# A change to a kernel

A Trainium2 kernel in raw Bass. Each change is traced through the code before it is run; then its result is given, and at the end why.

## The inputs

The reference program's inputs, by name, type and shape:

~~~text
L0_attn_hidden_states: float32 [2, 512, 512]
L0_attn_qkv_w: float32 [512, 1536]
L0_attn_qkv_b: float32 [1536]
L0_attn_out_w: float32 [512, 512]
L0_attn_out_b: float32 [512]
L0_ffn_W_gate: float32 [1376, 512]
L0_ffn_W_up: float32 [1376, 512]
L0_ffn_W_down: float32 [512, 1376]
L1_attn_Win: float32 [64, 512]
L1_attn_bin: float32 [64]
L1_attn_ln1_w: float32 [4, 64]
L1_attn_ln1_b: float32 [4, 64]
L1_attn_phz_re: float32 [4, 64]
L1_attn_phz_im: float32 [4, 64]
L1_attn_lc_re: float32 [4, 64]
L1_attn_lc_im: float32 [4, 64]
L1_attn_sc_lin: float32 [4, 64]
L1_attn_ln2_w: float32 [4, 64]
L1_attn_ln2_b: float32 [4, 64]
L1_attn_W1: float32 [4, 256, 64]
L1_attn_b1: float32 [4, 256]
L1_attn_W2: float32 [4, 64, 256]
L1_attn_b2: float32 [4, 64]
L1_attn_lnl_w: float32 [64]
L1_attn_lnl_b: float32 [64]
L1_attn_Wout: float32 [512, 64]
L1_attn_bout: float32 [512]
L1_ffn_w_gate: float32 [8, 170, 64]
L1_ffn_w_up: float32 [8, 170, 64]
L1_ffn_w_down: float32 [8, 64, 170]
~~~

## The kernel

This version passes the check below. Parts that the changes do not touch are left out, as marked.

~~~python
import numpy as np
import concourse.bass as bass
from concourse import mybir
f32 = mybir.dt.float32
f32r = mybir.dt.float32r
bf16 = mybir.dt.bfloat16
ALU = mybir.AluOpType
ACT = mybir.ActivationFunctionType
AX = mybir.AxisListType
P = 128
B, S, E, H = 2, 512, 512, 32
D = E // H
NT = S // P
KC = E // P
FC = 11
GROUPS = 8
PAIRS = 16
# ... lines 18 to 32 left out
S_BANKS = [[(0, 3, 0)], [(0, 2, 0), (0, 0, 384)], [(0, 1, 0), (1, 1, 256)], [(1, 3, 0)], [(1, 2, 0), (1, 0, 384)]]
T_BANKS = [[(0, 0, 0), (0, 0, 1), (0, 0, 2), (0, 0, 3)], [(0, 1, 1), (0, 1, 2), (0, 1, 3), (0, 3, 3)],
# ... lines 35 to 42 stand in the diff
    if kt == 2:
        return 2 * 512 + 256 * hh
    return (3 * hh + (kt > 0)) * 512 + (384 if kt == 3 else 0)
def triple_slot(k):
    return k * 5 * PAIRS // TRIPLES
# ... lines 48 to 51 left out
def down_in(s):
    f = s - (5 * PAIRS + 1)
    return f if 0 <= f < FC else None
def score_in(s):
    return (s // 5, s % 5) if s < 5 * PAIRS else None
def turn_in(s):
    j = s // 5 - 1
    return (j, s % 5) if 0 <= j < PAIRS else None
def stack_in(s):
    j, i = s // 5, s % 5
    return (j // 2 + 1, i) if j % 2 == 1 and i < 4 and j // 2 + 1 < GROUPS else None
def pv_in(s):
    j, i = s // 5, s % 5
# ... lines 65 to 75 stand in the diff
        if ctx_in(s) is not None:
            at["ctx", ctx_in(s)] = len(at)
        if stack_in(s):
# ... lines 79 to 86 stand in the diff
assert TURNS % 2 == 0
U_QKV, U_FFN, U_DOWN, U_OUT = 0, 12, 12 + 2 * FC, 12 + 3 * FC
UNITS = U_OUT + KC
RAW, SPLIT = 4, 5
W_GATE, W_UP, W_DOWN = range(3)
FLAT = OCT * H8 * C1 // P
HCOLS = FC * P
# ... lines 94 to 125 left out
    take(len(items))
    return seq
# ... lines 128 to 138 stand in the diff
        if offset is None:
            offset = at[0]
            at[0] += (size + 31) // 32 * 32
        return nc.alloc_sbuf_tensor_at(name, shape, dt, offset=BASE + offset)
# ... lines 143 to 151 left out
    out_bias = sb("out_bias", [P, E], f32)
# ... lines 153 to 164 left out
    X = sb("X", [P, NT, E], f32)
# ... lines 166 to 172 left out
    CN = sb("CN", [P, NT, E], f32)
    o_stack = at[0]
# ... lines 175 to 178 left out
    o_pt = at[0]
# ... lines 180 to 189 left out
    sS = sb("sS", [P, 512], f32)
# ... lines 191 to 194 left out
    rstd = sb("rstd", [P, NT], f32)
# ... lines 196 to 203 stand in the diff
    hsh = [sb(f"hsh{n}", [P, S], f32r, offset=o_stack + 4096 * n) for n in range(2)]
    hsl = [sb(f"hsl{n}", [P, S], f32r, offset=o_stack + 4096 * n + 2048) for n in range(2)]
    CTh = sb("CTh", [P, KC, S], f32r, offset=o_p)
    CTl = sb("CTl", [P, KC, S], f32r, offset=o_p + 8192)
# ... lines 208 to 213 left out
    TU = sb("TU", [P, KC, HCOLS], f32r, offset=o_qk + 22528)
    TD = sb("TD", [P, FC, E], f32r, offset=o_h)
    H1 = sb("H1", [P, FC, S], f32, offset=o_pt)
    w1T = sb("w1T", [P, DEPTH, F1], f32, offset=o_pt + 22528)
    w2T = sb("w2T", [P, DEPTH, 2, C1], f32, offset=o_pt + 22528 + 4096)
# ... lines 219 to 224 left out
    woT = sb("woT", [P, E], f32, offset=o_bias)
    bout = sb("bout", [P, E], f32, offset=o_bias + 2048)
    sel = sb("sel", [8, NT, P], f32, offset=o_bias + 4096)
# ... lines 228 to 230 left out
    xn_last = sb("xn_last", [P, NT, E], f32, offset=o_work)
# ... lines 232 to 238 left out
    winH = sb("winH", [P, KC, 192], f32r, offset=o_h + 3072)
# ... lines 240 to 246 stand in the diff
    tr = [bank(f"tr{n}") for n in range(2)]
# ... lines 248 to 254 stand in the diff
    t1, ab1 = st_, wk12b
# ... lines 256 to 261 left out
    x2_stored = sem("x2_stored")
    raw_in = [sem(f"raw_in{n}") for n in range(RAW)]
    hi_done = sem("hi_done")
    unit_ready = sem("unit_ready")
# ... lines 266 to 272 left out
    turned = sem("turned")
    tr_free = [sem(f"tr_free{n}") for n in range(2)]
# ... lines 275 to 292 left out
    ct_hi = sem("ct_hi")
    o_ready = sem("o_ready")
    s_out = sem("s_out")
    dtanh = sem("dtanh")
    comb = sem("comb")
# ... lines 298 to 307 left out
    small1_in = sem("small1_in")
    x20_in = sem("x20_in")
    xb_in = sem("xb_in")
    arranged = sem("arranged")
    out_used = sem("out_used")
# ... lines 313 to 316 left out
    tu_in = sem("tu_in")
# ... lines 318 to 355 left out
    s1_free = sem("s1_free")
# ... lines 357 to 363 stand in the diff
    def block_of(w, i, k, rows, width):
        return (0 if SIGN[i, k] > 0 else P * FLAT) + (i ^ k) * rows * width
    def arrangement():
        out = []
        for w in (W_GATE, W_UP, W_DOWN):
            rows, width = (C1, H8) if w != W_DOWN else (H8, C1)
            pitch = OCT * width if w == W_DOWN else HCOLS
            for i in range(OCT):
                for k in range(0, OCT, 2):
                    o0, o1 = (block_of(w, i, k + x, rows, width) for x in range(2))
                    src = bass.AP(tensor=tern_d[w].tensor, offset=o0, ap=[[width, rows], [o1 - o0, 2], [1, width]])
                    dst = bass.AP(tensor=arr_d[w].tensor, offset=i * rows * pitch + k * width,
# ... lines 376 to 388 left out
    def unit_free(n):
# ... lines 390 to 392 left out
        if u < U_DOWN:
            return f_ready, FU * b + 12 + u - U_FFN + 1
        if u < U_OUT:
            return down_used, FC * b + u - U_DOWN + 1
        return out_used, KC * b + u - U_OUT + 1
    def hi_by_act(n):
# ... lines 399 to 408 stand in the diff
        @block.sync
        def _(sp):
            for dst, src in ((ident[:, :], A["ident"]), (rope[:, :, :, :], A["rope"]),
                             (tb[:, 0:2 * P], A["mask"])):
                sp.dma_start(dst, src).then_inc(const_in, 16)
            sp.dma_start(qkv_bias[:, :], qkvb_d.partition_broadcast(P)).then_inc(const_in, 16)
            sp.dma_start(out_bias[:, :], outb_d.partition_broadcast(P)).then_inc(const_in, 16)
            copies = list(ARRANGE)
            sp.dma_start(X[:, :, :], x_d[0].rearrange("t p e -> p t e")).then_inc(x_in, 16)
            for b in range(B):
                for u in range(UNITS):
                    n = b * UNITS + u
                    if n >= RAW:
                        sp.wait_ge(unit_ready, n - RAW + 1)
                    sp.dma_start(raw[n % RAW][:, :], w_d[u]).then_inc(raw_in[n % RAW], 16)
                    if b == 0 and u == RAW - 1:
                        for w in range(3):
                            sp.dma_start(wc[w][:, :], A["tern_w"][w]).then_inc(wc_in, 16)
                        for dst, src in ((centre_m[:, :], A["centre"]), (seq_mean[:, :], A["seq_mean"]), (vec[:, :], A["vec"]),
                                         (b1v[:, :], A["b1v"])):
                            sp.dma_start(dst, src).then_inc(small_in, 16)
                    if b == 0 and U_FFN + 4 <= u < U_DOWN:
                        if u == U_FFN + 4:
                            sp.wait_ge(tern_stored, 96)
                        for _ in range(6):
                            if copies:
                                sp.dma_start(*copies.pop(0)).then_inc(arranged, 16)
                    if b == 1 and u == 8:
                        sp.wait_ge(comb, 3 * NT)
                        sp.dma_start(x2_d[0].rearrange("t p e -> p t e"), X[:, :, :]).then_inc(x2_stored, 16)
                    if b == 1 and u == U_FFN:
                        sp.wait_ge(x2_stored, 16)
# ... lines 441 to 451 stand in the diff
                b, i = divmod(t, NT)
                sp.wait_ge(fin, 3 * (t + 1))
                sp.dma_start(out[b, i], X2[b][:, i, :]).then_inc(out_stored, 16)
            sp.wait_ge(out_stored, 16 * B * NT)
        @block.gpsimd
        def _(pool):
            nc.gpsimd.memset(half[:, :], -0.5).then_inc(ones_set, 1)
            nc.gpsimd.memset(V[:, :, :], 1.0).then_inc(ones_set, 1)
            def split(n):
                if not hi_by_act(n):
                    pool.wait_ge(raw_in[n % RAW], 16 * (n // RAW + 1))
                    if n >= SPLIT:
                        pool.wait_ge(*unit_free(n - SPLIT))
                    nc.gpsimd.tensor_scalar(Wh[n % SPLIT][:, :], raw[n % RAW][:, :], 1.0, 0.0, ALU.mult, ALU.add).then_inc(hi_done, 1)
                pool.wait_ge(hi_done, n + 1)
                nc.gpsimd.tensor_tensor(Wl[n % SPLIT][:, :], raw[n % RAW][:, :], F32(Wh[n % SPLIT][:, :]),
                                        ALU.subtract).then_inc(unit_ready, 1)
# ... lines 469 to 478 left out
            def stack(b, g):
                for t in range(2):
# ... lines 481 to 487 stand in the diff
                    nc.gpsimd.tensor_scalar(hi, src, 1.0, 0.0, ALU.mult, ALU.add).then_inc(ts_hi, 1)
                    pool.wait_ge(ts_hi, n + 1)
                    nc.gpsimd.tensor_tensor(lo, src, F32(hi), ALU.subtract).then_inc(ts_ready, 1)
            def polar():
                mult, add, sub = ALU.mult, ALU.add, ALU.subtract
# ... lines 493 to 517 left out
            def norm_rstd(k):
                pool.wait_ge(mv_ready, NT * (k + 1))
                nc.gpsimd.tensor_scalar(vep[:, :], mv[:, :, 1], EPS, 1.0, ALU.add, ALU.mult).then_inc(eps_added, 1)
                pool.wait_ge(eps_added, k + 1)
                nc.gpsimd.tensor_tensor(rstd[:, :], vep[:, :], half[:, 0:NT], ALU.pow).then_inc(rstd_ready, 1)
            pool.wait_ge(ones_set, 2)
            norm_rstd(0)
            for b in range(B):
                u0 = UNITS * b
# ... lines 527 to 534 left out
                stack(b, 0)
                done = 13
                for j in range(PAIRS):
                    if j % 2 == 0 and j // 2 + 1 < GROUPS:
                        stack(b, j // 2 + 1)
                    upto = min(U_DOWN, U_FFN + (2 * FC * (j + 2) + PAIRS - 1) // PAIRS)
                    for n in range(done, upto):
# ... lines 542 to 554 stand in the diff
                    pool.wait_ge(h_ready1, 1 + 2 * (l - 2) + 1)
                nc.gpsimd.tensor_scalar(TAB[l % 2][:, :, 0], ph[:, 4:6, l], 1.0, 0.0, mult, add).then_inc(tab_step, 1)
            def table_double(l, e):
# ... lines 558 to 561 left out
                nc.gpsimd.tensor_scalar(tabB[:, :, 0:m], T[:, :, 0:m], T[:, 1, m - 1:m], 1.0, mult, mult).then_inc(tab_step, 1)
# ... lines 563 to 569 stand in the diff
            pool.wait_ge(wout_in, 16)
            nc.gpsimd.tensor_scalar(winH[:, :, :], winR[:, :, :], 1.0, 0.0, mult, add).then_inc(win_hi, 1)
# ... lines 572 to 576 left out
            for n_step, step in enumerate(STEPS1):
# ... lines 578 to 589 left out
                elif step[0] == "norm":
                    norm_rstd(3)
                elif step[0] == "var":
# ... lines 593 to 595 left out
                elif step[0] == "centre" and step[1] % 2 == 1 and step[1] // 2 + 2 < DEPTH:
                    l = step[1] // 2 + 2
                    todo += [(l, -1)] + [(l, e) for e in range(9)]
# ... lines 599 to 605 stand in the diff
                    m = nc.tensor.transpose(tr[n % 2][:, c * P:(c + 1) * P], src, ident[:, :])
                m.then_inc(turned, 1)
            def passes(acc, lh, ll, rh, rl, first, last):
                nc.tensor.matmul(acc, lh, rh, start=first, stop=False)
                nc.tensor.matmul(acc, ll, rh, start=False, stop=False)
                return nc.tensor.matmul(acc, lh, rl, start=False, stop=last)
            def unit(b, u):
                n = UNITS * b + u
                return Wh[n % SPLIT], Wl[n % SPLIT]
            def stack_turn(b, g, i):
                t, p = divmod(i, 2)
                pe.wait_ge(ts_ready, 2 * (GROUPS * b + g) + t + 1)
# ... lines 618 to 626 left out
            nc.tensor.matmul(cx[:, 0:3], V[:, 0, 0:P], asum[:, :], start=True, stop=True).then_inc(tot_ready, 1)
            def norm_turn(k):
                pe.wait_ge(xn_ready, NT * (k + 1))
                for kc in range(KC):
                    n = norm_use(k, kc)
                    if n >= 2:
                        pe.wait_ge(tr_free[n % 2], n // 2)
                    for t in range(NT):
                        m = nc.tensor.transpose(tr[n % 2][:, t * P:(t + 1) * P], NORM[k][1][:, t, kc * P:(kc + 1) * P], ident[:, :])
                    m.then_inc(turned, 1)
            norm_turn(0)
            for b in range(B):
                f0 = FU * b
                for t in range(3):
                    for i in range(NT):
                        n = 4 * t + i
                        if n >= 2:
                            pe.wait_ge(f_free, f0 + n - 1)
# ... lines 645 to 651 stand in the diff
                            if n == 0:
                                pe.wait_ge(*copied(b, ("xn", kc)))
                            wh, wl = unit(b, U_QKV + 4 * t + kc)
                            c = slice(i * P, (i + 1) * P)
# ... lines 656 to 661 stand in the diff
                    if score_in(s):
                        j, i = score_in(s)
# ... lines 664 to 671 stand in the diff
                        if n >= 3:
# ... lines 673 to 677 left out
                    if ctx_in(s) is not None:
                        g = ctx_in(s)
                        pe.wait_ge(cu_ready, GROUPS * b + g + 1)
                        turn(b, ("ctx", g), [CU[:, t * P:(t + 1) * P] for t in range(NT)])
                    for triple in triples_in(s):
                        w, kc = divmod(triple, KC)
                        if kc == 0:
                            pe.wait_ge(unit_ready, UNITS * b + U_FFN + w + 1)
                            pe.wait_ge(f_free, f0 + 12 + w - 1)
                        wh, wl = unit(b, U_FFN + w)
                        c = slice(kc * P, (kc + 1) * P)
                        m = passes(fb[w % 2][:, :], wh[:, c], wl[:, c], XNh[:, kc, :], XNl[:, kc, :], kc == 0, kc == KC - 1)
                        if kc == KC - 1:
                            m.then_inc(f_ready, 1)
                    if score_in(s) and s % 5 == 2:
                        pe.wait_ge(s_half, PAIRS * b + j + 1)
# ... lines 694 to 699 stand in the diff
                        pe.wait_ge(unit_ready, UNITS * b + U_DOWN + f + 1)
                        if f == 0:
                            pe.wait_ge(s_free, 5 * PAIRS * (b + 1))
                            pe.wait_ge(f_free, f0 + FU)
                        wh, wl = unit(b, U_DOWN + f)
                        for t in range(NT):
# ... lines 706 to 711 stand in the diff
                        turn(b, ("p", j, i), [PR[j % 2][:, hh, p_off(qt) + kt * P:p_off(qt) + kt * P + P] for hh, kt, qt in T_BANKS[i]])
                    if pv_in(s) and pv_in(s)[1] < NT:
                        g, kt = pv_in(s)
                        gp = PAIRS * b + 2 * g
                        if kt == 0:
                            for x in range(5):
                                pe.wait_ge(*copied(b, ("p", 2 * g + 1, x)))
                            pe.wait_ge(f_free, f0 + 12)
                            if GROUPS * b + g:
                                pe.wait_ge(cu_ready, GROUPS * b + g)
                        for h in range(4):
                            c = t_col(h % 2, kt)
                            m = nc.tensor.matmul(cx[32 * h:32 * h + 32, kt * P:S], V[:, kt, (4 * g + h) * 32:(4 * g + h + 1) * 32],
                                                 PT[(gp + h // 2) % 3][:, c:c + S - kt * P], start=kt == 0, stop=kt == NT - 1,
# ... lines 726 to 756 stand in the diff
                    if u >= 2:
                        pe.wait_ge(g1_free, u - 1)
# ... lines 759 to 765 stand in the diff
                        for x in range(2):
                            last = norm_use(B + b, 2 + x)
                            pe.wait_ge(tr_free[last % 2], last // 2 + 1)
                T, (xh, xl) = (TG, TU)[mm], XN1[b]
                for kc in range(2 * halfway, 2 * halfway + 2):
                    lhs = T[:, kc, f * P:(f + 1) * P]
                    nc.tensor.matmul(fb[mm][:, :], lhs, xh[:, kc, :], start=kc == 0, stop=False)
# ... lines 773 to 787 left out
            for step in STEPS1:
                kind = step[0]
                if kind == "item":
                    it = step[2]
                    if it[0] == "hid":
                        hidden_item(step[1], *it[1:])
# ... lines 794 to 799 stand in the diff
                    pe.wait_ge(comb, 3 * NT * B)
                    for x in range(2):
                        last = norm_use(3, 2 + x)
                        pe.wait_ge(tr_free[last % 2], last // 2 + 1)
                    for b in range(B):
                        cols = slice(64 * (1 - b), 64 * (1 - b) + P)
# ... lines 806 to 820 left out
                elif kind == "rsT":
                    q = step[1]
                    pe.wait_ge(rs_ready, q + 1)
                    nc.tensor.transpose(tr[1][0:8, P:2 * P], rs1[:, :], ident[:, :]).then_inc(rst_ready, 1)
                elif kind == "spread":
                    q = step[1]
                    pe.wait_ge(rt_ready, q + 1)
                    if q == 0:
                        pe.wait_ge(small1_in, 80)
# ... lines 830 to 855 left out
            for t in range(B * NT):
# ... lines 857 to 859 left out
                rows = slice(64 * b, 64 * b + 64)
                nc.tensor.matmul(sc[t % 2][:, :], y2[rows, i * P:(i + 1) * P], woT[rows, :], start=True, stop=True).then_inc(s1_free, 1)
        @block.scalar
        def _(act):
            def copy_out(n, dst):
                act.wait_ge(turned, n + 1)
# ... lines 866 to 872 stand in the diff
                    act.dma_start(F32(T[:, kc, :]), arr_d[w][kc * P:(kc + 1) * P, :]).then_inc(done, 16)
# ... lines 874 to 876 left out
            def norm_hi(k):
                for kc in range(KC):
                    copy_out(norm_use(k, kc), NORM[k][2][0][:, kc, :]).then_inc(xh_ready, 1)
            def split_hi(n):
                act.wait_ge(raw_in[n % RAW], 16 * (n // RAW + 1))
                if n >= SPLIT:
                    act.wait_ge(*unit_free(n - SPLIT))
                act.wait_ge(hi_done, n)
                nc.scalar.activation(Wh[n % SPLIT][:, :], raw[n % RAW][:, :], ACT.Copy).then_inc(hi_done, 1)
            norm_hi(0)
            split_hi(0)
            for b in range(B):
# ... lines 889 to 892 left out
                if b == 0:
                    act.wait_ge(tern_ready, 6)
                    for w in range(3):
                        for x, src in enumerate((wp[w], wm[w])):
                            act.dma_start(tern_d[w][x].rearrange("(p n) -> p n", p=P), F32(src[:, :])).then_inc(tern_stored, 16)
                    act.wait_ge(tern_stored, 96)
                for s in range(SLOTS):
                    if score_in(s):
# ... lines 901 to 907 stand in the diff
                            e = nc.scalar.activation(PR[j % 2][:, hh, p_off(qt):p_off(qt) + w], sc[n % 3][:, c:c + w], ACT.Exp,
                                                     bias=nm[:, j % 2, S_COL[i] + x:S_COL[i] + x + 1], scale=-1.0)
                        e.then_inc(s_free, 1)
                    for w in ffn_units_after(s):
                        if w % 2 == 0:
# ... lines 913 to 917 left out
                                act.wait_ge(mask_ready, 2)
# ... lines 919 to 926 stand in the diff
                        nc.scalar.activation(hsh[f % 2][:, :], HT[:, f, :], ACT.Copy).then_inc(hs_hi, 1)
                    for u in range(U_DOWN, UNITS):
                        if s == DOWN_HI[u - U_DOWN]:
                            split_hi(UNITS * b + u)
                    if turn_in(s) and turn_in(s)[1] in T_BY_ACT:
                        j, i = turn_in(s)
# ... lines 933 to 966 stand in the diff
                    if x == 0:
                        act.wait_ge(*hidden(b, 2 * FC - 2))
# ... lines 969 to 983 stand in the diff
                    _, n, it = step
                    if it[0] == "hid" and it[3] == 0 and it[4] == 1:
# ... lines 986 to 991 left out
                        nc.scalar.activation(t1[:, :], fb[0][:, :], ACT.Tanh, scale=scales[:, 0:1]).then_inc(t1_ready, 1)
# ... lines 993 to 1009 left out
                elif kind == "turn":
                    act.wait_ge(out_used, KC * B)
# ... lines 1012 to 1017 left out
                elif kind == "rsT":
                    q = step[1]
                    act.wait_ge(rst_ready, q + 1)
                    nc.scalar.activation(rT[:, :], tr[1][0:8, P:2 * P], ACT.Copy).then_inc(rt_ready, 1)
# ... lines 1022 to 1040 left out
        def _(dve):
            def minus_hi(n, dst, hi):
# ... lines 1043 to 1049 stand in the diff
            nc.vector.tensor_copy(maskL[:, :], tb[:, 0:P]).then_inc(mask_ready, 1)
            nc.vector.tensor_copy(maskR[:, :], tb[:, P:2 * P]).then_inc(mask_ready, 1)
            def norm_stats(k):
                if k in (1, 2):
                    dve.wait_ge(xb_in, 16 * k)
                elif k == 0:
                    dve.wait_ge(x_in, 16)
                if k:
                    dve.wait_ge(xn_ready, NT * k)
                for t in range(NT):
                    nc.vector.bn_stats(stat[:, t, :], NORM[k][0][:, t, :]).then_inc(stats, 1)
                for t in range(NT):
                    dve.wait_ge(stats, NT * k + t + 1)
                    nc.vector.bn_aggr(mv[:, t, :], stat[:, t, :]).then_inc(mv_ready, 1)
            def norm_rows(k):
                dve.wait_ge(mv_ready, NT * (k + 1))
                dve.wait_ge(rstd_ready, k + 1)
                for t in range(NT):
                    nc.vector.tensor_scalar(NORM[k][1][:, t, :], NORM[k][0][:, t, :], mv[:, t, 0:1], rstd[:, t:t + 1],
                                            ALU.subtract, ALU.mult).then_inc(xn_ready, 1)
            def norm_lo(k):
                for kc in range(KC):
                    dve.wait_ge(xh_ready, KC * k + kc + 1)
                    minus_hi(norm_use(k, kc), NORM[k][2][1][:, kc, :], NORM[k][2][0][:, kc, :])
# ... lines 1074 to 1076 left out
            for b in range(B):
                if b == 0:
                    dve.wait_ge(tot_ready, 1)
                    mean = 1.0 / (OCT * H8 * C1)
                    nc.vector.tensor_scalar(theta[:, 0, :], cx[:, 0:3], mean, 0.5, ALU.mult, ALU.mult).then_inc(theta_ready, 1)
                    nc.vector.tensor_scalar(theta[:, 1, :], cx[:, 0:3], mean, -0.5, ALU.mult, ALU.mult).then_inc(theta_ready, 1)
# ... lines 1083 to 1087 left out
                for t in range(3):
                    for i in range(NT):
# ... lines 1090 to 1099 left out
                        if t == 2:
                            if b == 0 and i == 0:
                                dve.wait_ge(ones_set, 2)
                            nc.vector.tensor_tensor(V[:, i, :].rearrange("p (h c) -> p h c", c=32)[:, :, 0:D],
                                                    acc.rearrange("p (h d) -> p h d", d=D), bias.rearrange("p (h d) -> p h d", d=D),
                                                    ALU.add).then_inc(f_free, 1)
# ... lines 1106 to 1108 left out
                        nc.vector.tensor_tensor(rx[r % 2][:, :], acc, bias, ALU.add).then_inc(f_free, 1)
# ... lines 1110 to 1119 left out
                        nc.vector.tensor_tensor(QK[t][:, :, i, :], r1[r % 2][:, :].rearrange("p (g c) -> p g c", c=64),
                                                r2[:, :].rearrange("p (g c) -> p g c", c=64), ALU.add).then_inc(qk_ready, 1)
                for i in (1, 3):
                    stack_out(b, 0, i)
                for s in range(SLOTS):
                    if score_in(s):
# ... lines 1126 to 1129 left out
                        if i == 2:
                            m = nc.vector.tensor_reduce(nm[:, j % 2, col:col + 2], sc[n % 3][:, :].rearrange("p (a c) -> p a c", a=2),
                                                        AX.X, ALU.min)
                        else:
                            for x, (hh, qt, c) in enumerate(S_BANKS[i]):
                                m = nc.vector.tensor_reduce(nm[:, j % 2, col + x:col + x + 1], sc[n % 3][:, c:c + P * (qt + 1)],
                                                            AX.X, ALU.min)
# ... lines 1137 to 1143 stand in the diff
                            dve.wait_ge(*copied(b, ("ctx", g - 1)))
                        nc.vector.reciprocal(rinv[:, :], c3[:, :, D]).then_inc(rinv_ready, 1)
                        dve.wait_ge(rinv_ready, GROUPS * b + g + 1)
                        nc.vector.tensor_tensor(CN[:, :, g * 64:(g + 1) * 64].rearrange("p t (h d) -> p t h d", d=D),
                                                c3[:, :, 0:D].rearrange("p (t h) d -> p t h d", t=NT),
                                                rinv[:, :].rearrange("p (t h) -> p t h", t=NT).unsqueeze(3).broadcast_to([P, NT, 4, D]),
                                                ALU.mult).then_inc(tr_free[n % 2], 1)
                    for w in ffn_units_after(s):
                        n = FC * b + w // 2
                        dve.wait_ge(f_ready, FU * b + 12 + w + 1)
                        if w % 2 == 0:
# ... lines 1155 to 1157 left out
                            nc.vector.scalar_tensor_tensor(out=ab[:, :], in0=tb[:, :], scalar=1.0, in1=fb[0][:, :],
                                                           op0=ALU.add, op1=ALU.mult).then_inc(f_free, 1)
                        else:
                            dve.wait_ge(*hidden(b, w - 1))
                            nc.vector.tensor_tensor(HT[:, w // 2, :], ab[:, :], fb[1][:, :], ALU.mult)\
# ... lines 1163 to 1170 stand in the diff
                        j, i = turn_in(s)
                        gp = PAIRS * b + j
                        if i == 1 and gp == 0:
# ... lines 1174 to 1197 stand in the diff
                    dve.wait_ge(comb, 3 * n + 1)
                    dve.wait_ge(s_out, n + 1)
                    nc.vector.tensor_tensor(ab[:, :], ab[:, :], sS[:, :], ALU.mult).then_inc(comb, 1)
# ... lines 1201 to 1210 stand in the diff
                ins.then_inc(conv_step, 1)
                dve.wait_ge(conv_step, steps[0])
            dve.wait_ge(comb, 3 * NT * B)
# ... lines 1214 to 1219 left out
            def normed(q):
                dve.wait_ge(rb_ready, q + 1)
                dve.wait_ge(ds_ready, q + 1)
                nc.vector.tensor_tensor(y_[:, :], dS[:, :], tr[0][:, :], ALU.mult).then_inc(y_ready, 1)
                dve.wait_ge(y_ready, q + 1)
            for step in STEPS1:
                kind = step[0]
                if kind == "item":
                    _, n, it = step
                    if it[0] == "hid" and it[4] == 1:
# ... lines 1230 to 1232 left out
                        if mm == 0:
# ... lines 1234 to 1236 left out
                            nc.vector.scalar_tensor_tensor(out=ab1[:, :], in0=t1[:, :], scalar=1.0, in1=fb[0][:, :],
                                                           op0=ALU.add, op1=ALU.mult).then_inc(g1_free, 1)
                        else:
# ... lines 1240 to 1242 left out
                            nc.vector.tensor_tensor(H1[:, f, :], ab1[:, :], fb[1][:, :], ALU.mult).then_inc(g1_free, 1)
# ... lines 1244 to 1359 left out
        for kc in range(KC):
# ... lines 1361 to 1392 left out
def kernel(**inputs):
# ... lines 1394 to 1397 left out
    A = {name: nc.dram_tensor(name, a.shape, mybir.dt.from_np(a.dtype), kind="ExternalInput").ap() for name, a in arrays.items()}
# ... lines 1399 to 1402 left out
~~~

## The check

Each version is built for the chip and then run in the instruction-level simulator with its race detector on. The run must end, and the outputs must be finite and agree with the reference within bounds. A version can fail by a data race, a semaphore race, a deadlock, NaN or inf, wrong values, a read of memory that it has not written, or a refusal by the build. The simulator fills memory that was never written with NaN and refuses most reads of bytes that still belong to an earlier tile.

## Change 1, to the kernel above

~~~diff
--- before.py
+++ after.py
@@ -35,8 +35,10 @@
            [(0, 2, 2), (0, 2, 3), (1, 2, 2), (1, 2, 3)],
            [(1, 0, 0), (1, 0, 1), (1, 0, 2), (1, 0, 3)], [(1, 1, 1), (1, 1, 2), (1, 1, 3), (1, 3, 3)]]
 T_BY_ACT = (0, 2, 3)
-SLOTS = 5 * (PAIRS + 3)
+SLOTS = 5 * PAIRS + FC + 1
 TRIPLES = 2 * FC * KC
+LAST_DOWN = 5 * PAIRS + FC
+NORM_STATS, NORM_ROWS, NORM_TURN = 5 * PAIRS + 4, 5 * PAIRS + 6, 5 * PAIRS + 8
 def p_off(qt):
     return P * qt * (qt + 1) // 2
 def t_col(hh, kt):
@@ -65,11 +67,10 @@
     return ((j - 3) // 2, i) if j % 2 == 1 and 3 <= j <= 2 * GROUPS + 1 else None
 def ctx_in(s):
     j, i = s // 5, s % 5
-    return (j - 4) // 2 if j % 2 == 0 and j >= 4 and i == 0 and (j - 4) // 2 < GROUPS else None
+    g = (j - 4) // 2
+    return g if j % 2 == 0 and j >= 4 and i == (1 if g < GROUPS - 1 else 0) and g < GROUPS else None
 def turn_order():
     at = {}
-    for kc in range(KC):
-        at["xn", kc] = len(at)
     for i in range(4):
         at["stack", 0, i] = len(at)
     for s in range(SLOTS):
@@ -79,8 +80,12 @@
             at["stack", *stack_in(s)] = len(at)
         if turn_in(s):
             at["p", *turn_in(s)] = len(at)
-    for kc in range(KC):
-        at["ctxf", kc] = len(at)
+        if s == NORM_TURN:
+            for kc in range(KC):
+                at["xn", kc] = len(at)
+        if s == LAST_DOWN:
+            for kc in range(KC):
+                at["ctxf", kc] = len(at)
     return at
 TURN = turn_order()
 TURNS = len(TURN)
@@ -128,11 +133,11 @@
 def seq_count(seq, name, q):
     return sum(1 for x in seq if x[0] == name and x[1] == q)
 STEPS1 = steps1()
-DOWN_HI = [5 * PAIRS - 4 + n for n in range(FC + KC)]
+DOWN_HI = [min(5 * PAIRS - 3 + n, LAST_DOWN) for n in range(FC + KC)]
 AHEAD, HS = 2, 4
 def down_number(b, pr, f):
     return FC * (2 * b + pr) + f
-def program(nc, A, out, stop_after_block0=False):
+def program(nc, A, out):
     at = [0]
     def sb(name, shape, dt, offset=None):
         size = int(np.prod(shape[1:])) * (2 if dt == bf16 else 4)
@@ -196,8 +201,8 @@
     rinv = sb("rinv", [P, 16], f32)
     assert BASE + at[0] <= nc.sbuf_usable_end, at[0]
     xn_first = sb("xn_first", [P, NT, E], f32, offset=o_h)
-    xn_later = sb("xn_later", [P, NT, E], f32, offset=o_pt)
-    XB = sb("XB", [P, NT, E], f32, offset=o_pt + 8192)
+    xn_later = [sb(f"xn_later{b}", [P, NT, E], f32, offset=o_pt + 10240 * ((PAIRS * (b + 1) - 3) % 3)) for b in range(B)]
+    XB = sb("XB", [P, NT, E], f32, offset=o_stack + 8192)
     rx = [sb(f"rx{n}", [P, E], f32, offset=o_h + 8192 + 2048 * n) for n in range(2)]
     r1 = [sb(f"r1{n}", [P, E], f32, offset=o_h + 12288 + 2048 * n) for n in range(2)]
     r2 = sb("r2", [P, E], f32, offset=o_h + 16384)
@@ -240,7 +245,7 @@
     winL = sb("winL", [P, KC, 192], f32r, offset=o_h + 6144)
     XN1 = [(XNh, XNl), (XMh, XMl)]
     X2 = [X20, X]
-    NORM = [(X, xn_first, XN1[0]), (XB, xn_later, XN1[0]), (XB, xn_later, XN1[0]), (X, xn_last, XN1[1])]
+    NORM = [(X, xn_first, XN1[0]), (XB, xn_later[0], XN1[0]), (XB, xn_later[1], XN1[0]), (X, xn_last, XN1[1])]
     def bank(name):
         return nc.alloc_psum_tensor(name, [P, 512], f32)
     sc = [bank(f"sc{n}") for n in range(3)]
@@ -248,7 +253,7 @@
     cx = bank("cx")
     fb = [bank(f"fb{n}") for n in range(2)]
     dn = [sc[0], sc[1], sc[2], fb[0]]
-    ob = [fb[1], cx]
+    ob = [fb[1], cx, tr[0], tr[1]]
     OUT_TILES = (3, 0, 1, 2)
     dn1 = [sc[2], cx]
     MT, MZ = [tz, z_], [y_, dS]
@@ -357,7 +362,7 @@
     fin = sem("fin")
     scale_ready = sem("scale_ready")
     x_d, w_d, qkvb_d, outb_d = A["x"], A["w0"], A["qkv_b"], A["out_b"]
-    x2_d = out if stop_after_block0 else nc.dram_tensor("x2_scratch", (B, NT, P, E), f32, kind="Internal").ap()
+    x2_d = nc.dram_tensor("x2_scratch", (B, NT, P, E), f32, kind="Internal").ap()
     tern_d = [nc.dram_tensor(f"tern{w}", (2, P * FLAT), f32, kind="Internal").ap() for w in range(3)]
     arr_d = [nc.dram_tensor(f"arranged{w}", shape, f32, kind="Internal").ap() for w, shape in
              enumerate(((E, HCOLS), (E, HCOLS), (HCOLS, E)))]
@@ -399,10 +404,12 @@
         u = n % UNITS
         return u < U_FFN or u >= U_DOWN
     def copied(b, key):
-        n = TURNS * b + TURN[key]
+        n = use(b, key)
         return tr_free[n % 2], n // 2 + 1
     def norm_use(k, kc):
-        return TURNS * k + TURN["xn", kc] if k <= B else TURNS * B + KC + kc
+        return kc if k == 0 else use(k - 1, ("xn", kc)) if k <= B else KC + TURNS * B + kc
+    def use(b, key):
+        return KC + TURNS * b + TURN[key]
     def hidden(b, w):
         return f_free, FU * b + 12 + w + 1
     with nc.Block() as block:
@@ -441,11 +448,6 @@
                         sp.dma_start(X[:, :, :], x_d[1].rearrange("t p e -> p t e")).then_inc(x_in, 16)
             assert not copies
             sp.wait_ge(arranged, 16 * len(ARRANGE))
-            if stop_after_block0:
-                sp.wait_ge(comb, 3 * NT * B)
-                sp.dma_start(x2_d[1].rearrange("t p e -> p t e"), X[:, :, :]).then_inc(x2_stored, 16)
-                sp.wait_ge(x2_stored, 16 * B)
-                return
             sp.wait_ge(proj_ready, 1)
             sp.dma_start(F32(TD[:, :, :]), arr_d[W_DOWN].rearrange("(c p) e -> p c e", p=P)).then_inc(td_in, 16)
             for t in range(B * NT):
@@ -481,7 +483,7 @@
                     n = 2 * (GROUPS * b + g) + t
                     if n >= 2:
                         b0, g0 = divmod(GROUPS * b + g - 1, GROUPS)
-                        pool.wait_ge(turned, TURNS * b0 + TURN["stack", g0, 2 * t + 1] + 1)
+                        pool.wait_ge(turned, use(b0, ("stack", g0, 2 * t + 1)) + 1)
                     src = QK[t][:, g, :, :].rearrange("p t (h d) -> p (t h) d", d=D).unsqueeze(2).broadcast_to([P, 16, 2, D])
                     dst = TS[t][:, :, :].rearrange("p n (a c d) -> p n a c d", a=2, c=2)
                     hi, lo = (dst[:, :, :, 0, :], dst[:, :, :, 1, :]) if t == 0 else (dst[:, :, 0, :, :], dst[:, :, 1, :, :])
@@ -542,13 +544,11 @@
                         split(u0 + n)
                     done = max(done, upto)
                 for n in range(done, UNITS):
-                    split(u0 + n)
+                    if n == U_DOWN + 8:
+                            split(u0 + n)
                 if b == 0:
                     polar()
-                if not (stop_after_block0 and b):
-                    norm_rstd(b + 1)
-            if stop_after_block0:
-                return
+                norm_rstd(b + 1)
             mult, add, sub = ALU.mult, ALU.add, ALU.subtract
             def table_start(l):
                 if l >= 2:
@@ -563,7 +563,7 @@
                 pool.wait_ge(tab_step, base + 2)
                 nc.gpsimd.tensor_tensor(T[:, 0, m:2 * m], tabA[:, 0, 0:m], tabB[:, 1, 0:m], sub).then_inc(tab_step, 1)
                 nc.gpsimd.tensor_tensor(T[:, 1, m:2 * m], tabB[:, 0, 0:m], tabA[:, 1, 0:m], add).then_inc(tab_step, 1)
-            pool.wait_ge(turned, TURNS * (B - 1) + TURN["p", PAIRS - 1, 4] + 1)
+            pool.wait_ge(turned, use(B - 1, ("p", PAIRS - 1, 4)) + 1)
             table_start(0)
             for e in range(9):
                 table_double(0, e)
@@ -599,7 +599,7 @@
         @block.tensor
         def _(pe):
             def turn(b, key, blocks):
-                n = TURNS * b + TURN[key]
+                n = use(b, key)
                 if n >= 2:
                     pe.wait_ge(tr_free[n % 2], n // 2)
                 for c, src in enumerate(blocks):
@@ -645,7 +645,7 @@
                         elif b and n == 0:
                             pe.wait_ge(comb, 3 * NT * (b - 1) + 1)
                         elif b:
-                            pe.wait_ge(s_out, NT * b - 1)
+                            pe.wait_ge(s_out, NT * (b - 1) + 1)
                         for kc in range(KC):
                             if i == 0:
                                 pe.wait_ge(unit_ready, UNITS * b + U_QKV + 4 * t + kc + 1)
@@ -656,6 +656,8 @@
                             m = passes(fb[n % 2][:, :], XNh[:, kc, c], XNl[:, kc, c], wh[:, :], wl[:, :], kc == 0, kc == KC - 1)
                             if kc == KC - 1:
                                 m.then_inc(f_ready, 1)
+                if b:
+                    pe.wait_ge(comb, 3 * NT * b)
                 for i in range(4):
                     stack_turn(b, 0, i)
                 for s in range(SLOTS):
@@ -664,8 +666,6 @@
                         g, n = j // 2, 5 * PAIRS * b + s
                         if n == 0:
                             pe.wait_ge(mask_ready, 2)
-                        elif s == 0:
-                            pe.wait_ge(comb, 3 * NT * b)
                         if i == 0:
                             for x in range(4):
                                 pe.wait_ge(*copied(b, ("stack", g, x)))
@@ -694,6 +694,9 @@
                         score(sc[n % 3], q, k, j, *S_BANKS[2][1]).then_inc(s_ready, 1)
                     if stack_in(s):
                         stack_turn(b, *stack_in(s))
+                    if s == LAST_DOWN:
+                        for kc in range(2):
+                            turn(b, ("ctxf", kc), [CN[:, t, kc * P:(kc + 1) * P] for t in range(NT)])
                     if down_in(s) is not None:
                         f = down_in(s)
                         pe.wait_ge(hs_ready, FC * b + f + 1)
@@ -706,6 +709,9 @@
                             c = slice(t * P, (t + 1) * P)
                             m = passes(dn[t][:, :], hsh[f % 2][:, c], hsl[f % 2][:, c], wh[:, :], wl[:, :], f == 0, f == FC - 1)
                         m.then_inc(down_used, 1)
+                    if s == LAST_DOWN:
+                        for kc in range(2, KC):
+                            turn(b, ("ctxf", kc), [CN[:, t, kc * P:(kc + 1) * P] for t in range(NT)])
                     if turn_in(s):
                         j, i = turn_in(s)
                         pe.wait_ge(s_free, 5 * PAIRS * b + 5 * j + (3 if i < 2 else 5))
@@ -726,31 +732,22 @@
                                                  skip_group_check=True)
                         if kt == NT - 1:
                             m.then_inc(pv_done, 1)
+                    if s == NORM_TURN:
+                        norm_turn(b + 1)
                 for kc in range(KC):
-                    pe.wait_ge(*copied(b, ("ctx", GROUPS - 1)))
-                    turn(b, ("ctxf", kc), [CN[:, t, kc * P:(kc + 1) * P] for t in range(NT)])
-                for first in (0, 2):
-                    if first:
-                        if not (stop_after_block0 and b):
-                            norm_turn(b + 1)
-                        pe.wait_ge(s_out, NT * b + 2)
-                    for kc in range(KC):
-                        if not first:
-                            pe.wait_ge(*copied(b, ("ctxf", kc)))
-                            pe.wait_ge(unit_ready, UNITS * b + U_OUT + kc + 1)
-                        wh, wl = unit(b, U_OUT + kc)
-                        for x in range(2):
-                            i = OUT_TILES[first + x]
-                            c = slice(i * P, (i + 1) * P)
-                            m = passes(ob[x][:, :], CTh[:, kc, c], CTl[:, kc, c], wh[:, :], wl[:, :], kc == 0, kc == KC - 1)
-                            if kc == KC - 1 and x == 0:
-                                m.then_inc(o_ready, 1)
-                        if first:
+                    pe.wait_ge(*copied(b, ("ctxf", kc)))
+                    pe.wait_ge(unit_ready, UNITS * b + U_OUT + kc + 1)
+                    wh, wl = unit(b, U_OUT + kc)
+                    for x, i in enumerate(OUT_TILES):
+                        if kc == 0 and x == 2:
+                            pe.wait_ge(*copied(b, ("ctxf", KC - 2)))
+                            pe.wait_ge(*copied(b, ("ctxf", KC - 1)))
+                        c = slice(i * P, (i + 1) * P)
+                        m = passes(ob[x][:, :], CTh[:, kc, c], CTl[:, kc, c], wh[:, :], wl[:, :], kc == 0, kc == KC - 1)
+                        if x == NT - 1:
                             m.then_inc(out_used, 1)
                         elif kc == KC - 1:
                             m.then_inc(o_ready, 1)
-            if stop_after_block0:
-                return
             def hidden_item(n, b, f, mm, halfway):
                 u = 2 * (FC * b + f) + mm
                 if halfway == 0:
@@ -759,7 +756,7 @@
                     elif mm == 0:
                         pe.wait_ge(comb, 3 * NT * (B - 1) + 1)
                     else:
-                        pe.wait_ge(s_out, NT * B - 1)
+                        pe.wait_ge(s_out, NT * (B - 1) + 1)
                     if b == 0 and f == 0:
                         pe.wait_ge((tg_in, tu_in)[mm], 16 * KC)
                     if f == 0 and mm == 0:
@@ -794,6 +791,7 @@
                     else:
                         down_item(*it[1:])
                 elif kind == "turn":
+                    pe.wait_ge(comb, 3 * NT * B)
                     norm_turn(3)
                 elif kind == "proj":
                     pe.wait_ge(win_ready, 1)
@@ -866,7 +864,7 @@
                 return nc.scalar.activation(dst, tr[n % 2][:, :], ACT.Copy)
             def stack_out(b, g, i):
                 t, p = divmod(i, 2)
-                n = TURNS * b + TURN["stack", g, i]
+                n = use(b, ("stack", g, i))
                 copy_out(n, (QS, KS)[t][g % 2][:, p, :]).then_inc(tr_free[n % 2], 1)
             def load_rows(w, T, done, chunks):
                 for kc in chunks:
@@ -901,7 +899,7 @@
                         j, i = score_in(s)
                         n = 5 * PAIRS * b + s
                         if i == 0 and j >= 2:
-                            act.wait_ge(turned, TURNS * b + TURN["p", j - 2, 4] + 1)
+                            act.wait_ge(turned, use(b, ("p", j - 2, 4)) + 1)
                         act.wait_ge(m_ready, n + 1)
                         for x, (hh, qt, c) in enumerate(S_BANKS[i]):
                             w = P * (qt + 1)
@@ -919,8 +917,8 @@
                             nc.scalar.activation(tb[:, :], fb[0][:, :], ACT.Tanh, scale=0.5).then_inc(tanh_ready, 1)
                     if stack_in(s) and stack_in(s)[1] % 2 == 0:
                         stack_out(b, *stack_in(s))
-                    if down_in(s) is not None:
-                        f = down_in(s)
+                    if down_in(s + 1) is not None:
+                        f = down_in(s + 1)
                         act.wait_ge(*hidden(b, 2 * f + 1))
                         if f >= 2:
                             act.wait_ge(down_used, FC * b + f - 1)
@@ -933,34 +931,39 @@
                         gp = PAIRS * b + j
                         if i == 0 and gp >= 3:
                             act.wait_ge(pv_done, (gp - 3) // 2 + 1)
-                        n = TURNS * b + TURN["p", j, i]
+                        n = use(b, ("p", j, i))
                         copy_out(n, PT[gp % 3][:, 512 * i:512 * i + 512]).then_inc(tr_free[n % 2], 1)
                     if pv_in(s) and pv_in(s)[1] == NT:
                         g = pv_in(s)[0]
                         act.wait_ge(pv_done, GROUPS * b + g + 1)
                         if g:
-                            act.wait_ge(turned, TURNS * b + TURN["ctx", g - 1] + 1)
+                            act.wait_ge(turned, use(b, ("ctx", g - 1)) + 1)
                         nc.scalar.activation(CU[:, :], cx[:, :], ACT.Copy).then_inc(cu_ready, 1)
-                        if g == GROUPS - 1 and not (stop_after_block0 and b):
-                            if b:
-                                act.wait_ge(x2_stored, 16)
-                            act.dma_start(XB[:, :, :], (x2_d[0] if b else x_d[1]).rearrange("t p e -> p t e")).then_inc(xb_in, 16)
-                            if b:
-                                load_rows(W_UP, TU, tu_in, range(KC - 1))
-                                for dst, src in ((w1T[:, :, :], A["w1T"]), (w2T[:, :, :, :], A["w2T"]), (woT[:, :], A["woT"]),
-                                                 (sel[:, :, :], A["sel"]), (bout[:, :], A["bout"].partition_broadcast(P))):
-                                    act.dma_start(dst, src).then_inc(small1_in, 16)
-                    if b == B - 1 and s == 5 * PAIRS and not stop_after_block0:
+                    if s == 5 * PAIRS:
+                        if b:
+                            act.wait_ge(x2_stored, 16)
+                        act.dma_start(XB[:, :, :], (x2_d[0] if b else x_d[1]).rearrange("t p e -> p t e")).then_inc(xb_in, 16)
+                    if s == NORM_TURN:
+                        norm_hi(b + 1)
+                    if b == B - 1 and s == LAST_DOWN - 1:
+                        load_rows(W_UP, TU, tu_in, range(KC - 1))
+                        for dst, src in ((w1T[:, :, :], A["w1T"]), (w2T[:, :, :, :], A["w2T"]), (woT[:, :], A["woT"]),
+                                         (sel[:, :, :], A["sel"]), (bout[:, :], A["bout"].partition_broadcast(P))):
+                            act.dma_start(dst, src).then_inc(small1_in, 16)
+                    if s == LAST_DOWN:
+                        for kc in range(KC):
+                            copy_out(use(b, ("ctxf", kc)), CTh[:, kc, :]).then_inc(ct_hi, 1)
+                    if b == B - 1 and s == 5 * PAIRS:
                         act.wait_ge(*copied(b, ("stack", GROUPS - 1, 3)))
                         act.wait_ge(arranged, 16 * len(ARRANGE))
                         load_rows(W_GATE, TG, tg_in, range(KC))
-                for kc in range(KC):
-                    copy_out(TURNS * b + TURN["ctxf", kc], CTh[:, kc, :]).then_inc(ct_hi, 1)
-                if b == B - 1 and not stop_after_block0:
-                    act.wait_ge(turned, TURNS * b + TURN["ctxf", KC - 1] + 1)
+                if b == B - 1:
+                    act.wait_ge(turned, use(b, ("ctxf", KC - 1)) + 1)
                     load_rows(W_UP, TU, tu_in, [KC - 1])
+                if b < B - 1:
+                    split_hi(UNITS * (b + 1))
                 act.wait_ge(down_used, FC * (b + 1))
-                if b == B - 1 and not stop_after_block0:
+                if b == B - 1:
                     act.dma_start(winR[:, :, :], A["win"]).then_inc(wout_in, 16)
                     act.dma_start(X20[:, :, :], x2_d[0].rearrange("t p e -> p t e")).then_inc(x20_in, 16)
                 for x, i in enumerate(OUT_TILES):
@@ -969,15 +972,9 @@
                     else:
                         act.wait_ge(comb, 3 * (NT * b + x - 1) + 1)
                     nc.scalar.activation(tb[:, :], dn[i][:, :], ACT.Tanh, scale=0.25).then_inc(dtanh, 1)
-                    if x == 1 and not (stop_after_block0 and b):
-                        norm_hi(b + 1)
-                        if b < B - 1:
-                            split_hi(UNITS * (b + 1))
                 if b == 0:
                     act.wait_ge(polar_ready, 1)
                     nc.scalar.activation(decay[:, :], ph[:, 7, :], ACT.Tanh).then_inc(decay_ready, 1)
-            if stop_after_block0:
-                return
             for step in STEPS1:
                 kind = step[0]
                 if kind == "item":
@@ -1043,7 +1040,7 @@
                 nc.vector.tensor_tensor(dst, tr[n % 2][:, :], F32(hi), ALU.subtract).then_inc(tr_free[n % 2], 1)
             def stack_out(b, g, i):
                 t, p = divmod(i, 2)
-                n = TURNS * b + TURN["stack", g, i]
+                n = use(b, ("stack", g, i))
                 dve.wait_ge(turned, n + 1)
                 nc.vector.tensor_copy((QS, KS)[t][g % 2][:, p, :], tr[n % 2][:, :]).then_inc(tr_free[n % 2], 1)
             dve.wait_ge(const_in, 80)
@@ -1137,7 +1134,7 @@
                         m.then_inc(m_ready, 1)
                     if ctx_in(s) is not None:
                         g = ctx_in(s)
-                        n = TURNS * b + TURN["ctx", g]
+                        n = use(b, ("ctx", g))
                         dve.wait_ge(turned, n + 1)
                         c3 = tr[n % 2][:, :].rearrange("p (n c) -> p n c", c=32)
                         if g:
@@ -1163,8 +1160,8 @@
                                 .then_inc(f_free, 1)
                     if stack_in(s) and stack_in(s)[1] % 2 == 1:
                         stack_out(b, *stack_in(s))
-                    if down_in(s) is not None:
-                        f = down_in(s)
+                    if down_in(s + 1) is not None:
+                        f = down_in(s + 1)
                         dve.wait_ge(hs_hi, FC * b + f + 1)
                         nc.vector.tensor_tensor(hsl[f % 2][:, :], HT[:, f, :], F32(hsh[f % 2][:, :]), ALU.subtract).then_inc(hs_ready, 1)
                     if turn_in(s) and turn_in(s)[1] not in T_BY_ACT:
@@ -1174,24 +1171,27 @@
                             dve.wait_ge(tern_stored, 96)
                         if i == 1 and gp >= 3:
                             dve.wait_ge(pv_done, (gp - 3) // 2 + 1)
-                        n = TURNS * b + TURN["p", j, i]
+                        n = use(b, ("p", j, i))
                         dve.wait_ge(turned, n + 1)
                         nc.vector.tensor_copy(PT[gp % 3][:, 512 * i:512 * i + 512], tr[n % 2][:, :])\
                             .then_inc(tr_free[n % 2], 1)
-                more = not (stop_after_block0 and b)
-                for kc in range(KC):
-                    dve.wait_ge(ct_hi, KC * b + kc + 1)
-                    minus_hi(TURNS * b + TURN["ctxf", kc], CTl[:, kc, :], CTh[:, kc, :])
-                if more:
-                    norm_stats(b + 1)
-                    norm_rows(b + 1)
+                    if s == NORM_STATS:
+                        norm_stats(b + 1)
+                    if s == NORM_ROWS:
+                        norm_rows(b + 1)
+                    if s == NORM_TURN:
+                        norm_lo(b + 1)
+                    if s == LAST_DOWN:
+                        for kc in range(KC):
+                            dve.wait_ge(ct_hi, KC * b + kc + 1)
+                            minus_hi(use(b, ("ctxf", kc)), CTl[:, kc, :], CTh[:, kc, :])
                 dve.wait_ge(x_in, 16 * (b + 1))
                 for x, i in enumerate(OUT_TILES):
                     n = NT * b + x
-                    dve.wait_ge(*((o_ready, 3 * b + x + 1) if x < 3 else (out_used, KC * (b + 1))))
+                    dve.wait_ge(*((o_ready, (NT - 1) * b + x + 1) if x < NT - 1 else (out_used, KC * (b + 1))))
                     if n:
                         dve.wait_ge(comb, 3 * n)
-                    nc.vector.tensor_tensor(sS[:, :], ob[x % 2][:, :], out_bias[:, :], ALU.add).then_inc(s_out, 1)
+                    nc.vector.tensor_tensor(sS[:, :], ob[x][:, :], out_bias[:, :], ALU.add).then_inc(s_out, 1)
                     dve.wait_ge(dtanh, n + 1)
                     nc.vector.scalar_tensor_tensor(out=ab[:, :], in0=tb[:, :], scalar=1.0, in1=dn[i][:, :],
                                                    op0=ALU.add, op1=ALU.mult).then_inc(comb, 1)
@@ -1201,10 +1201,6 @@
                     dve.wait_ge(comb, 3 * n + 2)
                     nc.vector.scalar_tensor_tensor(out=X[:, i, :], in0=ab[:, :], scalar=0.25, in1=X[:, i, :],
                                                    op0=ALU.mult, op1=ALU.add).then_inc(comb, 1)
-                    if x == 1 and more:
-                        norm_lo(b + 1)
-            if stop_after_block0:
-                return
             steps = [0]
             def step_done(ins):
                 steps[0] += 1
~~~

### Trace

1. Hunks in order.
- Constants: `SLOTS` becomes 92, `LAST_DOWN` 91, `NORM_STATS/ROWS/TURN` 84/86/88.
- `ctx_in` moves to i == 1 except for the last group. `turn_order` puts "xn" at slot 88 and "ctxf" at slot 91.
- `DOWN_HI` becomes `min(77 + n, 91)`. `stop_after_block0` goes everywhere.
- `xn_later` becomes two tiles inside PT. `XB` moves to `o_stack + 8192`. `ob` becomes four banks: fb[1], cx, tr[0], tr[1].
- `use` and `norm_use` renumber the `tr` turns.
- Pool: the tail split loop and the guard of `norm_rstd(b + 1)`.
- PE: comb and s_out waits, ctxf turns around the last down step, `norm_turn(b + 1)` at 88, and one output pass over four banks.
- ACT: XB load at slot 80, `down_in(s + 1)`, norm and ctxf copies inside the slots, TU and small loads at slot 90.
- DVE: the same work moved into slots, and `sS` read from `ob[x]`.

2. Turn numbering. Block 0 has norm turns 0..3, then `use(0, key) = 4 + TURN[key]`. The turns are 32 stack, 80 p, 8 ctx, 4 xn and 4 ctxf, so TURNS = 128, which is even and satisfies `assert TURNS % 2 == 0`. The dictionary order within a slot is ctx, stack, p, xn, ctxf. PE issues ctx, then stack, then p, with `norm_turn` after p at slot 88. Slot 91 holds no p turn (p ends at slot 84) and the last ctx is j = 18, i = 0, slot 90. The order agrees.

3. New homes for XB and xn_later. XB starts at `o_stack + 8192`, past hsh/hsl (which end at `o_stack + 8192`). Is the region still read by scores when ACT loads it at slot 80? ACT passed `act.wait_ge(m_ready, n + 1)` with n = 79. DVE's minimum for bank 79 reads that score output, so the score matmuls precede it. The owner of those bytes is declared on left-out lines, so only the score reader is closed here. xn_later[0] lies at PT index 13 % 3 = 1, last filled by pair 13 and read by PV of g = 6, slots 75 to 78. DVE writes it at slot 86 at the earliest. What on DVE waits for that PV? The ctx of g = 6 at slot 81 waits `turned`; PE's turn waits `cu_ready` 7, and ACT's copy waits `pv_done` 7. That closes it for block 0.

4. Pool's tail. Before the change the loop was `for n in range(done, UNITS): split(u0 + n)`. Now it reads `if n == U_DOWN + 8:` with `split(u0 + n)` inside. Constants: U_FFN = 12, FC = 11, U_DOWN = 34, U_OUT = 45, UNITS = 49. In the pair loop, j = 14 gives `upto = min(34, 12 + (22 * 16 + 15) // 16)` = min(34, 34), so `done` = 34. The tail runs n = 34..48. Only n = 42 enters `split`; 34..41 and 43..48 are skipped. Does another engine make the low halves of those units?

5. Who increments `unit_ready`? The printed increment is in Pool's `split`: `tensor_tensor(Wl..., ALU.subtract).then_inc(unit_ready, 1)`. ACT's `split_hi` writes only Wh and increments `hi_done`. After units 0..33, `unit_ready` is 34. Pool then calls `split(42)`. `hi_by_act(42)` is true for u >= U_DOWN (`return u < U_FFN or u >= U_DOWN`), so Pool goes to `pool.wait_ge(hi_done, 43)`.

6. Can `hi_done` reach 43? ACT must do units 34..42 in order. SP loads unit n after `sp.wait_ge(unit_ready, n - RAW + 1)`: unit 37 needs 34, which holds; unit 38 needs 35. Nothing after unit 33 has incremented `unit_ready`, so SP stops before loading unit 38. ACT's `DOWN_HI` calls come at slots 77, 78, 79, 80, 81 for units 34..38. The first four proceed: unit 37 has raw_in, and `unit_free(32)` is an FFN `f_ready` count. At slot 81 `split_hi(38)` waits `raw_in[2]` >= 16 * 10. Units 2, 6, ..., 34 have given it nine increments, 144. It waits for 160, and unit 38 is the load that SP withholds. `hi_done` stays at 38, Pool waits for 43, SP waits for Pool: a closed cycle.

7. The other engines at that point. PE at slot 81 has f = 0 and waits `pe.wait_ge(unit_ready, UNITS * b + U_DOWN + f + 1)`, which is 35, before its turn (15, 1). DVE at slot 81 finishes hsl for f = 1 and then waits `turned` for ("p", 15, 1), which PE issues after the blocked wait. All five queues stop in block 0. For units 34 to 42 no semaphore on this path has another incrementer in the printed text, and no schedule changes the counts.

8. Second check on the same loop: `norm_rstd(b + 1)` stands after the loop and `polar()`. DVE's `norm_rows(1)` at slot 86 waits `rstd_ready` 2. The stall comes earlier, at slot 81, so this wait is not reached; it would depend on Pool leaving the tail too.

9. Remaining places, briefly. The four output banks: PE waits both `copied(b, ("ctxf", KC - 2))` and `copied(b, ("ctxf", KC - 1))` before writing tr[0] and tr[1], and DVE counts `(NT - 1) * b + x + 1` against three `o_ready` increments per block, so the counts match. `use` is defined inside `program` after `norm_use` but before any call. No new operand puts PSUM under Pool or DMA. The output code lies after the stall anyway.

10. Could something fail before slot 81? Block 0 up to slot 80 is close to the earlier order: ctx turns move one slot later, `hsh` for f = 0 is made at slot 80 after the last score wait, and `XB` is loaded at 80. No race was established there, though the owner of the XB bytes was not fully closed. The skipped `split` calls are certain on every schedule and rank first: Pool at `hi_done` 43, SP at `unit_ready` 35, ACT at `raw_in[2]` 160, PE at `unit_ready` 35. The forecast is a run that never ends, in block 0's down projection.

Verdict before the run: it deadlocks (chance of passing: 2 in 100).

### Result

The version deadlocked.

~~~text
DeadlockException: Deadlock detected!
simulate(): machine quiescent with 14 timeline(s) still parked — deadlock:
  Core 0: PE waits for ACT, ACT waits for PE.
  Core 0: PE is stuck at I-1382 (Matmult, kernel.py:609): tr_free1 (Sem119) is 2 and must be >= 62. ACT I-6455 (Activation, kernel.py:864) would add 1, but comes 35 instructions after I-6396, where ACT is stuck; 129 more instructions would add to it.
  Core 0: ACT is stuck at I-6396 (EventSemaphore, just before kernel.py:883): f_ready (Sem121) is 0 and must be >= 4. PE I-1399 (Matmult, kernel.py:611) would add 1, but comes 14 instructions after I-1382, where PE is stuck; 67 more instructions would add to it.
  Core 0: SP is stuck at I-220 (DMACopy, kernel.py:430): unit_ready (Sem109) is 5 and must be >= 6. PL I-552 (TensorTensor, kernel.py:469) would add 1, but comes 7 instructions after I-541, where PL is stuck; 64 more instructions woul
~~~

## Trying a fix

PE waits in the first QKV group for `tr_free1` 62, has 2. `copied(0, ("xn", 0))` goes through `use`: TURN 32 + 80 + 7 = 119, turn 123, 123 // 2 + 1 = 62. That is the next block's norm, at slot 88; block 0's own norm holds turns 0 to 3. ACT's `f_ready` wait for 4 follows. The renumbered `use` and moved "xn" keys set it off. The wait must use `norm_use(b, kc)`. SP's message is cut; its unit_ready 5 of 6 follows too. Behind it lies step 4's Pool tail: every unit needs `split`. Merely restoring that deadlocks: `norm_rstd(b + 1)` would follow unit 48, whose high half ACT makes at slot 91, after `norm_hi`. It belongs before unit 42, past the statistics of slot 84.

~~~diff
--- before.py
+++ after.py
@@ -546,8 +546,8 @@
                 for n in range(done, UNITS):
                     if n == U_DOWN + 8:
-                            split(u0 + n)
+                        norm_rstd(b + 1)
+                    split(u0 + n)
                 if b == 0:
                     polar()
-                norm_rstd(b + 1)
             mult, add, sub = ALU.mult, ALU.add, ALU.subtract
             def table_start(l):
@@ -651,5 +651,6 @@
                                 pe.wait_ge(unit_ready, UNITS * b + U_QKV + 4 * t + kc + 1)
                             if n == 0:
-                                pe.wait_ge(*copied(b, ("xn", kc)))
+                                last = norm_use(b, kc)
+                                pe.wait_ge(tr_free[last % 2], last // 2 + 1)
                             wh, wl = unit(b, U_QKV + 4 * t + kc)
                             c = slice(i * P, (i + 1) * P)
~~~

The QKV wait now names turns 0 to 3 in block 0 and the slot 88 turns of block 0 in block 1. Pool makes every low half: units up to 41 feed PE through slot 88, and `rstd` comes before unit 42, needed at slot 89. The new risk is `polar()`, now after `norm_rstd(1)`: left-out lines may share bytes with `xn_later`. The moved `XB` and earlier loads are a smaller risk of a race. Chance of passing: 77 in 100.

The patched version passed the check.

The run confirms both mends together; neither hunk was tested alone, and the patched version was not run on a chip. The patch cures the fault: the QKV wait names the block's own norm, and Pool splits every unit again. The forecast's fear about `polar()` rested on left-out lines; the check found no race there. Nothing that the change set out to do is given up, and the printed lines show no other place to mend.

## Why change 1 failed

The rule is that a wait may not count an increment that depends on the waiting engine's own later work. `TURN` only numbers turns; `copied` turns a number into a wait, so moving a key moves every wait that looks it up. Before the change, "xn" headed each block, and block 0's key named the norm made ahead of it.

For Pool the rule is that `unit_ready` counts units in order, and that a step which other engines wait for must not stand behind splits that need those engines first. The unconditional `split` and the late norm protected the old loop.

A chip would hang too: the Trainium skill's page on hangs names an unsatisfiable set of semaphore waits as a cause. The wait itself follows from the code.

The trace in hindsight. The outcome was right by a wrong cause. Steps 4 to 6 decided it on the skipped `split` calls, which the run never reached.

Step 8, "The stall comes earlier, at slot 81", is false: PE stops before slot 0, in the first QKV group.

Step 10 rests on "Block 0 up to slot 80 is close to the earlier order", which passes over the changed QKV wait. It is false in "Pool at `hi_done` 43, SP at `unit_ready` 35, ACT at `raw_in[2]` 160, PE at `unit_ready` 35": in the run SP needs `unit_ready` 6, ACT `f_ready` 4 and PE `tr_free1` 62. Its "in block 0's down projection" is false too, step 6 places ACT at slot 81 with `hi_done` at 38, and step 7 places PE and DVE at slot 81, which none of the three reached.

Step 2 counted the turns correctly but never followed the new "xn" number to its waiters.

The loop fault recounts correctly (`unit_ready` 34, unit 38 withheld) but was not run alone; the patched version lacks it. The owner of the `XB` bytes is still not printed, but the patched version keeps `XB` at the same offset, and the check found no race there.

To carry over. When a change moves a key in a table that numbers turns, recompute every wait that looks the key up, unchanged lines included, and check that the counted increment does not depend, directly or through another engine, on later work of the waiting engine.
